# A change to a kernel

A Trainium2 kernel in raw Bass. Each change is traced through the code before it is run; then its result is given, and at the end why.

## The inputs

From the reference program:

~~~python
kernel_name = 'mk_seq_preln_d1_jaxref_r8_666f2c'
~~~

The reference program's inputs, by name, type and shape:

~~~text
L0_attn_x: float32 [4, 1024, 128]
L0_attn_q_w: float32 [128, 128]
L0_attn_k_w: float32 [128, 128]
L0_attn_v_w: float32 [128, 128]
L0_attn_o_w: float32 [128, 128]
L0_ffn_Wqkv: float32 [6, 128, 3072]
L0_ffn_q_scale: float32 [6, 64]
L0_ffn_k_scale: float32 [6, 64]
L0_ffn_Wo: float32 [6, 1024, 128]
L0_ffn_ln_g: float32 [6, 128]
L0_ffn_ln_b: float32 [6, 128]
L0_ffn_W1: float32 [6, 128, 682]
L0_ffn_b1: float32 [6, 682]
L0_ffn_W2: float32 [6, 341, 128]
L0_ffn_b2: float32 [6, 128]
~~~

## The kernel

This version passes the check below. Parts that the changes do not touch are left out, as marked.

~~~python
import numpy as np
import concourse.bass as bass
from concourse import mybir
from contextlib import ExitStack
F32 = mybir.dt.float32
F32R = mybir.dt.float32r
BF16 = mybir.dt.bfloat16
ALU = mybir.AluOpType
ACT = mybir.ActivationFunctionType
X = mybir.AxisListType.X
P = 128
MASKED = -1e26
# ... lines 13 to 16 left out
        self.B, self.L, self.D = x.shape
        self.depth = wqkv.shape[0]
# ... lines 19 to 45 left out
class TokenNorm:
    GROUP = 4
    def __init__(self, nc, ctx, name, x_all, ident, turned_ps):
        def sb(part, shape):
            return ctx.enter_context(nc.sbuf_tensor(f"{name}_{part}", shape, F32))
        self.sems = []
        def sem(part):
            self.sems.append(ctx.enter_context(nc.semaphore(f"{name}_{part}")))
            return self.sems[-1]
        n = self.GROUP
        self.x_all, self.ident, self.ps = x_all, ident, turned_ps
# ... lines 57 to 78 left out
    def tensor(self, pe, t):
        n = self.GROUP
        pe.wait_ge(self.normed, START + n * (t + 1))
        for k in range(n):
            mm = pe.transpose(self.ps[:, k * P:(k + 1) * P], self.xn[:, k, :], self.ident[:, :])
        mm.then_inc(self.turned, 1)
def prepare(nc, g, x_all, va, ident, x, q_w, k_w, v_w, parts_d):
    B, L, D = g.B, g.L, g.D
    HA, HDA = g.a_heads, g.a_hd
    GT = 4 * P
    GROUPS = B * L // GT
    PER = L // GT
    ctx = ExitStack()
    with ctx:
        def sb(name, shape, dt=F32):
            return ctx.enter_context(nc.sbuf_tensor(name, shape, dt))
# ... lines 95 to 97 left out
        def sem(name):
            sems.append(ctx.enter_context(nc.semaphore(name)))
            return sems[-1]
# ... lines 101 to 109 left out
        w_in = sem("a_w_in")
# ... lines 111 to 139 left out
        def _(pe):
            pe.wait_ge(w_in, START + 48)
            with pe.Fori(0, GROUPS) as t:
# ... lines 143 to 148 left out
                for k in range(4):
                    mm = pe.matmul(p_v[:, k * P:(k + 1) * P], xnT[:, k * P:(k + 1) * P], w[:, 2, :], start=True, stop=True)
# ... lines 151 to 187 left out
def hand_over(nc, g, x_all, hT, ident, x1_d):
    GT = 4 * P
    PER = g.L // GT
# ... lines 191 to 219 left out
def causal_attention(nc, g, x_all, va, ident, identb, cmask, o_w, parts_d, bias_d):
    B, L, D = g.B, g.L, g.D
    HA, HDA = g.a_heads, g.a_hd
    NB = L // P
    QUADS = HA // 4
    ROWS = 9 * HDA
    MROW = 96
# ... lines 227 to 230 left out
    HEAD = 6
    TURN_AT = [NPI - 6] * (QUADS - 1) + [NPI - 18]
    ctx = ExitStack()
    with ctx:
        def sb(name, shape, dt=F32):
            return ctx.enter_context(nc.sbuf_tensor(name, shape, dt))
# ... lines 237 to 239 left out
        def sem(name):
            sems.append(ctx.enter_context(nc.semaphore(name)))
            return sems[-1]
# ... lines 243 to 252 left out
        on = sb("on", [P, NB, D])
# ... lines 254 to 322 left out
        def _(pe):
            def max_piece(b, q, n):
# ... lines 325 to 336 left out
                mm = pe.matmul(out, qst[0:MROW, s, h, P * I:P * (I + 1)], kst[0:MROW, s, h, c0:c1],
                               start=True, stop=not diag)
                if diag:
                    mm = pe.matmul(out[:, c1 - c0 - P:c1 - c0], identb[:, :], cmask[:, :], start=False, stop=True)
# ... lines 341 to 346 left out
            def scores_t(b, q, k, h):
# ... lines 348 to 356 left out
                for J, at in PACKS[k]:
                    lo = J * P
                    while lo < L:
# ... lines 360 to 362 left out
                        mm = pe.matmul(p_exp[:, h % 2, o:o + hi - lo], kst[:, s, h, J * P:(J + 1) * P],
                                       qst[:, s, h, lo:hi], start=True, stop=not diag)
                        if diag:
                            mm = pe.matmul(p_exp[:, h % 2, o:o + P], cmask[:, :], identb[:, :],
                                           start=False, stop=True)
                        lo = hi
                mm.then_inc(st_done, 1)
            def pv(b, q, k):
# ... lines 371 to 377 left out
                for J, at in PACKS[k]:
                    for seg in range(2):
                        lo, hi = max(J * P, 512 * seg), 512 * (seg + 1)
                        if lo >= hi:
                            continue
                        for h in range(4):
                            o = at + lo - J * P
                            mm = pe.matmul(p_pv[32 * h:32 * h + HDA + 1, lo:hi], vc[:, J, 4 * q + h, :],
# ... lines 386 to 388 left out
            def turn_o(b, q):
                G = b * QUADS + q
                pe.wait_ge(ot_ok, START + G + 1)
                for i in range(NB):
                    mm = pe.transpose(p_pv[:, i * P:(i + 1) * P], ot[:, i * P:(i + 1) * P], ident[:, :])
                mm.then_inc(ot_turn, 1)
            def turn_all(b):
                pe.wait_ge(on_ok, START + QUADS * (b + 1))
                for i in range(NB):
                    mm = pe.transpose(p_pv[:, i * P:(i + 1) * P], on[:, i, :], ident[:, :])
                mm.then_inc(on_turn, 1)
            def out_proj(b):
                pe.wait_ge(onT_ok, START + b + 1)
                for i in range(NB):
                    mm = pe.matmul(p_pv[:, i * P:(i + 1) * P], onT[:, i * P:(i + 1) * P], wo[:, :], start=True, stop=True)
                mm.then_inc(proj_a, 1)
            def quad(b, q, ahead):
# ... lines 406 to 411 left out
                first, last = HEAD, TURN_AT[q]
# ... lines 413 to 461 left out
        def _(dve):
# ... lines 463 to 469 left out
            def merge(b, q):
# ... lines 471 to 473 left out
                half = 512 // P
# ... lines 475 to 499 left out
            def take_v(b):
                dve.wait_ge(proj_a, START + b)
                dve.sem_inc(dve_gate, 1)
                dve.tensor_copy(vc[:, :, :, :], va[:, bass.ds(b * NB, NB), :, :]).then_inc(v_cur, 1)
            def quad(b, q, ahead):
# ... lines 505 to 509 left out
                if q == QUADS - 1:
# ... lines 511 to 514 left out
                    dve.tensor_tensor(xb, xb, p_pv[:, :].rearrange("p (i n) -> p i n", n=P), ALU.add).then_inc(x1_ok, 1)
# ... lines 516 to 521 left out
            take_v(0)
# ... lines 523 to 529 left out
BASE = 16
NEWTON = 4
def one_newton(dve, y, x, t, step, base):
# ... lines 533 to 536 left out
    dve.scalar_tensor_tensor(y, t, -3.0, y, ALU.add, ALU.mult).then_inc(step, 1)
def deep_layers(nc, g, hT, ident, identb, tables_d, maskt, wqkv, qsc, ksc, wo, ln_g, ln_b, w1, b1, w2, b2):
    B, L, D = g.B, g.L, g.D
    NB, H, HD, CH, W = g.blocks, g.heads, g.hd, g.chunks, g.window
    HALF = HD // 2
    IN = g.inner
    FC = g.fchunks
    F = g.ffn
    GT = 512
    NG = L // GT
    QUAD = P // W
    WIN = 2 * W
    VROWS = 8
    ctx = ExitStack()
    with ctx:
        def sb(name, shape, dt=F32):
            return ctx.enter_context(nc.sbuf_tensor(name, shape, dt))
        def ps(name, shape):
            return ctx.enter_context(nc.psum_tensor(name, shape, F32))
        sems = []
        def sem(name):
# ... lines 558 to 564 stand in the diff
        w1_s = sb("w1_s", [P, 2 * FC, P])
        w2_in = sb("w2_in", [P, FC, D])
        w2_s = sb("w2_s", [P, FC, D])
        vec_in = sb("vec_in", [P, 2 * FC + 3])
        vec = sb("vec", [P, 2 * FC + 3])
# ... lines 570 to 576 stand in the diff
        nx = sb("nx", [P, 2, H])
        nlog = sb("nlog", [P, 2, H])
        nt = sb("nt", [P, 2, H])
        mroot = sb("mroot", [P, 4, GT // P])
        one = sb("one", [P, P])
        ones = sb("ones", [P, P])
        byc = sb("byc", [P, 2, 2, IN])
        bys = sb("bys", [P, 2, IN])
        qkr = sb("qkr", [P, 2, IN])
        v_s = sb("v_s", [P, 2, IN])
# ... lines 587 to 593 stand in the diff
        pT = sb("pT", [P, 2, CH // 2, P])
# ... lines 595 to 605 stand in the diff
        psc = ps("psc", [P, 2, 512])
        ptr = ps("ptr", [P, 2, 512])
        pads = sem("pads")
        w_in = sem("w_in")
        w_qk = sem("w_qk_kept")
        w_v = sem("w_v_kept")
        w_rot = sem("w_rot_kept")
# ... lines 613 to 619 stand in the diff
        rot_q = sem("q_products")
        rot_k = sem("k_products")
        sq_q = sem("q_squared")
# ... lines 623 to 636 left out
        rows = sem("row_sums")
        recip = sem("recip")
        p_normed = sem("p_normed")
        p_turned = sem("p_turned")
# ... lines 641 to 658 left out
        f_xg = sem("f_xg")
        f_gate = sem("f_gate")
        f_a = sem("f_a")
        f_gelu = sem("f_gelu")
        f_u = sem("f_u")
        f_out = sem("f_out")
        f_res = sem("f_res")
# ... lines 666 to 668 left out
        sp_gate = sem("sp_gate")
        block = ctx.enter_context(nc.Block())
        b1v = b1.rearrange("l (s f) -> l s f", s=2)
        LOADS = 2 + 2 * (2 + FC) + 2 + 3 + 2 + 1
# ... lines 673 to 679 left out
        def pb_clear(eng, k, M):
            if k == 0:
                eng.wait_ge(root_step, BASE + NEWTON * M + 1)
            elif k == 1:
                eng.wait_ge(f_u, BASE + FC * M + 1)
            elif k == 2:
                eng.wait_ge(f_u, BASE + FC * M + 3)
            else:
                eng.wait_ge(f_res, BASE + M + 1)
        @block.sync
        def _(sp):
            def load(l):
                sp.dma_start(wqkv_in[:, :], wqkv[l]).then_inc(w_in, 16)
                sp.dma_start(wo_in[:, :, :], wo[l].rearrange("(c p) n -> p c n", p=P)).then_inc(w_in, 16)
                for s in range(2):
                    full = F // P * P
                    sp.dma_start(w1_in[:, s * FC:s * FC + F // P, :],
                                 w1[l, :, s * F:s * F + full].rearrange("d (c f) -> d c f", f=P)).then_inc(w_in, 16)
                    sp.dma_start(w1_in[:, s * FC + F // P, 0:F - full],
                                 w1[l, :, s * F + full:(s + 1) * F]).then_inc(w_in, 16)
                    for c in range(FC):
                        m = min(P, F - c * P)
                        sp.dma_start(vec_in[0:m, s * FC + c:s * FC + c + 1],
                                     b1v[l, s, c * P:c * P + m].unsqueeze(1)).then_inc(w_in, 16)
                sp.dma_start(w2_in[:, 0:F // P, :],
                             w2[l, 0:F // P * P, :].rearrange("(c p) n -> p c n", p=P)).then_inc(w_in, 16)
                sp.dma_start(w2_in[0:F - F // P * P, F // P, :], w2[l, F // P * P:F, :]).then_inc(w_in, 16)
                for i, t in enumerate((ln_g, ln_b, b2)):
                    sp.dma_start(vec_in[:, 2 * FC + i:2 * FC + i + 1], t[l].unsqueeze(1)).then_inc(w_in, 16)
# ... lines 709 to 723 stand in the diff
                sp.sem_inc(sp_gate, 1)
                sp.wait_ge(f_cen, BASE + M - t)
                sp.sem_inc(sp_gate, 1)
                sp.dma_start(fs[0:64, t * GT:(t + 1) * GT], hT[0:64, b, 1 + t * GT:1 + (t + 1) * GT]).then_inc(fs_in, 16)
                lo, hi = t * GT + min(t, 1), min((t + 1) * GT + 1, L)
                sp.dma_start(fs[64:P, lo:hi], hT[64:P, b, lo:hi]).then_inc(fs_in, 16)
            def windows(n, j):
                G = n * NB + j
                now, old, half = j % 2, 1 - j % 2, IN // 2
                sp.wait_ge(v_kept, BASE + 2 * G + 2)
                sp.sem_inc(sp_gate, 1)
                sp.wait_ge(pvd, BASE + 2 * G)
                sp.sem_inc(sp_gate, 1)
                for a in range(2):
                    at, col = 64 * a, slice(a * half, (a + 1) * half)
                    sp.dma_start(v_win[at:at + W, 0, :], v_s[P - W:P, old, col]).then_inc(v_placed, 16)
                    sp.dma_start(v_win[at + W:at + WIN, 0, :], v_s[0:W, now, col]).then_inc(v_placed, 16)
                    sp.dma_start(v_win[at:at + WIN, 2, :], v_s[W:W + WIN, now, col]).then_inc(v_placed, 16)
                sp.dma_start(v_win[WIN:P, 1, :], v_s[0:WIN, now, half:IN]).then_inc(v_placed, 16)
                sp.dma_start(v_win[0:WIN, 3, :], v_s[WIN:P, now, 0:half]).then_inc(v_placed, 16)
            def round_(n, b, before, ahead, first=False, last=False, fetch=None):
                for j in range(NB):
                    windows(n, j)
# ... lines 747 to 757 stand in the diff
                        sp.wait_ge(w_o, BASE + fetch)
                        sp.sem_inc(sp_gate, 1)
                        sp.wait_ge(w_v, BASE + fetch)
                        sp.sem_inc(sp_gate, 1)
                        sp.wait_ge(w_qk, BASE + fetch)
                        sp.sem_inc(sp_gate, 1)
                        sp.wait_ge(w_rot, BASE + fetch)
                        sp.sem_inc(sp_gate, 1)
# ... lines 766 to 772 stand in the diff
                for i in range(B - 2):
                    round_(l * B + i + 1, i + 1, i, i + 2)
                round_(l * B + (B - 1), B - 1, B - 2, 0)
                round_(l * B + B, 0, B - 1, 1, fetch=l + 2)
            l = g.depth - 2
            for i in range(B - 2):
                round_(l * B + i + 1, i + 1, i, i + 2)
            round_(l * B + (B - 1), B - 1, B - 2, 0)
            round_(l * B + B, 0, B - 1, 1)
            l = g.depth - 1
            for i in range(B - 2):
                round_(l * B + i + 1, i + 1, i, i + 2)
            round_(l * B + (B - 1), B - 1, B - 2, None, last=True)
# ... lines 786 to 809 stand in the diff
                    half = t % 2
                    if half == 0:
                        pe.wait_ge(scaled, BASE + 2 * G + part + 1)
# ... lines 813 to 816 left out
                    for c in range(4):
                        s = (half * 4 + c) * P
                        mm = pe.transpose(ptr[:, half, c * P:(c + 1) * P], qkr[:, part, s:s + P], ident[:, :])
                    mm.then_inc(qk_turned, 1)
            def scores(n, j):
# ... lines 822 to 827 left out
                for s in range(2):
                    pe.matmul(psc[:, s, :], identb[:, :], maskt[:, 1 if j == 0 else 0, :], start=True, stop=False,
                              skip_group_check=True)
                k0 = (j % 2) * P
                for p in range(CH):
                    a, pp = p // 4, p % 4
                    at = (2 * pp + a) * WIN
                    for r in range(QUAD):
                        skip = W if j == 0 and r == 0 else 0
                        for s in range(2):
                            mm = pe.matmul(psc[W * r:W * r + W, s, at + skip:at + WIN],
                                           qT[64 * s:64 * s + 64, p, W * r:W * r + W],
                                           kT[64 * s:64 * s + 64, p, k0 + W * r + skip:k0 + W * r + WIN],
                                           start=False, stop=True, skip_group_check=True)
                mm.then_inc(scored, 1)
            def turn_p(n, j, turned):
# ... lines 844 to 846 left out
                    pe.wait_ge(qk_kept, BASE + 4 * C + 8)
                else:
                    pe.wait_ge(o_kept, BASE + 2 * C)
# ... lines 850 to 856 stand in the diff
                pe.wait_ge(p_kept, BASE + 2 * C + 2)
                pe.wait_ge(v_placed, BASE + 16 * VROWS * (C + 1))
                pe.sem_inc(pe_gate, 1)
                for r in range(QUAD):
                    for pp in range(4):
                        for s in range(2):
                            for a in range(2):
# ... lines 864 to 869 left out
                                mm = pe.matmul(ptr[64 * s:64 * s + 64, a, pp * P + W * r:pp * P + W * r + W], v,
                                               pT[at:at + 64, s, pp, W * r:W * r + W], start=True, stop=True,
                                               skip_group_check=True)
                                if r == QUAD - 1 and pp == 3 and s == 1:
                                    mm.then_inc(pvd, 1)
            def out_proj(n, j):
                C = n * NB + j
                for c in range(CH):
                    if c % 4 == 0:
                        pe.wait_ge(o_kept, BASE + 2 * C + 1 + c // 4)
                    mm = pe.matmul(psc[:, 0, 0:P], wo_s[:, c, :], oT[:, c, :], start=(c == 0), stop=(c == CH - 1))
                mm.then_inc(wod, 1)
            def mlp_mean(M, t):
                pe.wait_ge(fs_in, BASE + 32 * (M + 1))
                pe.matmul(pb[:, 0, :], ones[:, :], fs[:, t * GT:(t + 1) * GT], start=True, stop=True).then_inc(f_mean, 1)
            def mlp_var(M, t):
                pe.wait_ge(f_sq, BASE + M + 1)
                for k in range(GT // P):
                    mm = pe.matmul(pb[:, 1, k:k + 1], csq[:, k * P:(k + 1) * P], ones[:, 0:1], start=True, stop=True)
                mm.then_inc(f_var, 1)
            def mlp_spread(M, t):
                pe.wait_ge(f_rstd, BASE + M + 1)
                pe.matmul(pb[:, 1, :], one[:, :], rstd[:, :], start=True, stop=True).then_inc(f_spread, 1)
            def mlp_up(M, t, c):
                for s in (1, 0):
                    if c == 0 and s:
                        pe.wait_ge(f_xg, BASE + M + 1)
                    if c == 2:
                        pe.wait_ge(f_gelu if s else f_u, BASE + FC * M + 2)
                    pe.matmul(pb[:, 1 - s, :], w1_s[:, s * FC + c, :], xg[:, :], start=True, stop=True)\
                        .then_inc(f_gate if s else f_a, 1)
            def mlp_down(M, t):
                for c in range(FC):
                    pe.wait_ge(f_u, BASE + FC * M + FC)
                    mm = pe.matmul(pb[:, 0, :], w2_s[:, c, :], u[:, c, :], start=(c == 0), stop=(c == FC - 1))
                mm.then_inc(f_out, 1)
# ... lines 906 to 917 left out
            def slot(n, j, ahead=True, body=True, behind=True, feed=True, fed=True, swap=None, fresh=None):
# ... lines 919 to 923 left out
                if ahead:
                    if j == NB - 1 and swap is not None:
                        pe.wait_ge(w_qk, BASE + swap + 1)
# ... lines 927 to 968 left out
                if behind:
                    if body:
                        pe.wait_ge(less, BASE + 2 * G + 1)
                    if j == 1 and fresh is not None:
                        pe.wait_ge(w_o, BASE + fresh + 1)
                    out_proj(nc_, jc)
            def round_(n, first=False, last=False, swap=None, fresh=None):
                for j in range(NB):
                    slot(n, j, ahead=not (last and j == NB - 1), behind=not (first and j == 0),
                         feed=not (first and j < 5), fed=not (first and j < 6), swap=swap, fresh=fresh)
            pe.wait_ge(pads, BASE + 1)
            pe.wait_ge(w_qk, BASE + 1)
# ... lines 981 to 995 left out
        def _(act):
            def square(n, j, part):
                A = n * NB + j
                act.wait_ge(rot_k if part else rot_q, BASE + A + 1)
# ... lines 1000 to 1003 left out
            def keep_qk(n, j, part):
                G = n * NB + j
                for t in (2 * part, 2 * part + 1):
                    half = t % 2
# ... lines 1008 to 1010 left out
                    src = ptr[:, half, :].rearrange("p (c n) -> p c n", c=4)
                    if part == 0:
                        op = act.activation(qT[:, 4 * half:4 * half + 4, :], src, ACT.Copy)
                    else:
                        o = W + (j % 2) * P
                        op = act.activation(kT[:, 4 * half:4 * half + 4, o:o + P], src, ACT.Copy)
# ... lines 1017 to 1023 left out
            def keep_halo(n, j):
                G = n * NB + j
                act.wait_ge(qk_kept, BASE + 4 * G + 4)
                act.activation(kT[:, :, 0:W], kT[:, :, 2 * P:2 * P + W], ACT.Copy).then_inc(k_halo, 1)
            def keep_p(n, j):
                C = n * NB + j
                for s in range(2):
                    act.wait_ge(p_turned, BASE + 2 * C + s + 1)
                    act.activation(pT[:, s, :, :].rearrange("p i n -> p (i n)"), ptr[:, s, :],
                                   ACT.Copy).then_inc(p_kept, 1)
            def keep_v(n, j):
                G = n * NB + j
                for c in range(2):
                    act.wait_ge(proj_v, BASE + 2 * G + c + 1)
                    if c == 0:
                        act.wait_ge(v_placed, BASE + 16 * VROWS * G)
                        act.wait_ge(pvd, BASE + 2 * G - 2)
                    act.activation(v_s[:, j % 2, c * 512:(c + 1) * 512], pa[:, c, :], ACT.Copy).then_inc(v_kept, 1)
            def exps(n, j):
# ... lines 1043 to 1049 stand in the diff
                for a in range(2):
                    act.wait_ge(pvd, BASE + 2 * C + a + 1)
                    act.activation(oT[:, 4 * a:4 * a + 4, :].rearrange("p c n -> p (c n)"), ptr[:, a, :],
# ... lines 1053 to 1058 stand in the diff
                act.wait_ge(f_a, BASE + FC * M)
                act.activation(xg[:, :], xn[:, :], ACT.Identity, bias=vec[:, 2 * FC + 1:2 * FC + 2],
                               scale=vec[:, 2 * FC:2 * FC + 1]).then_inc(f_xg, 1)
            def mlp_gelu(M, c):
                act.wait_ge(f_gate, BASE + FC * M + c + 1)
                if c == 0:
                    act.wait_ge(f_out, BASE + M)
                act.activation(gl[:, c, :], pb[:, 0, :], ACT.Gelu,
                               bias=vec[:, FC + c:FC + c + 1]).then_inc(f_gelu, 1)
            def mlp_roots(M):
                act.wait_ge(root_step, BASE + NEWTON * M + 1)
# ... lines 1070 to 1090 stand in the diff
                k, M, t = piece(n, j)
                if body:
                    keep_qk(n, j, 0)
                if ahead:
                    square(na, ja, 0)
                if body:
                    keep_qk(n, j, 1)
                    if j % 2:
                        keep_halo(n, j)
                if ahead:
                    square(na, ja, 1)
                if behind:
# ... lines 1103 to 1108 stand in the diff
                    mlp_square(M)
                if feed and k == 1:
                    mlp_gain(M)
                if feed and k == 2:
                    mlp_gelu(M, 1)
                    if behind:
# ... lines 1115 to 1117 left out
                if body:
                    exps(n, j)
                if behind and not (feed and k == 2):
                    keep_o(nc_, jc)
                if feed and k == 0:
                    mlp_roots(M)
# ... lines 1124 to 1138 stand in the diff
                if fresh is not None and j == 5:
# ... lines 1140 to 1151 stand in the diff
            take_rot(0)
            square(0, 0, 0)
            square(0, 0, 1)
            roots(0, 0)
# ... lines 1156 to 1173 stand in the diff
                A = n * NB + j
                dve.wait_ge(added, BASE + 2 * A - 1 + part)
                dve.wait_ge(scaled, BASE + 2 * A - 3 + part)
                dve.wait_ge(proj_k if part else proj_q, BASE + A + 1)
                bank = pb if part else pa
# ... lines 1179 to 1183 left out
                dve.tensor_tensor(byc[:, j % 2, part, :].rearrange("p (h d) -> p h d", d=HD),
                                  bank[:, :, :].rearrange("p a (h d) -> p (a h) d", d=HD),
                                  rot[:, part, 0, j, :].unsqueeze(1).broadcast_to([P, H, HD]),
                                  ALU.mult).then_inc(rot_k if part else rot_q, 1)
            def sums(n, j, part):
                A = n * NB + j
                dve.wait_ge(sq_k if part else sq_q, BASE + A + 1)
                dve.tensor_reduce(ss[:, part, :], sq[:, part, :].rearrange("p (h d) -> p h d", d=HD), X, ALU.add)\
# ... lines 1192 to 1196 left out
            def norms(n, j):
                A = n * NB + j
                dve.wait_ge(rooted, BASE + A + 1)
                dve.sem_inc(dve_gate, 1)
                one_newton(dve, *[t.rearrange("p a h -> p (a h)") for t in (rn[:, j % 2, :, :], nx[:, :, :], nt[:, :, :])],
                           norm_step, NEWTON * A)
            def maxima(n, j):
                G = n * NB + j
                dve.wait_ge(scored, BASE + G + 1)
                for s in range(2):
                    dve.tensor_reduce(top[:, s, :], psc[:, s, :].rearrange("p (h k) -> p h k", k=WIN), X, ALU.max)\
                        .then_inc(maxed, 1)
            def subtract(n, j):
                G = n * NB + j
# ... lines 1211 to 1225 stand in the diff
                               psumr[:, :, :].rearrange("p s h -> p (s h)")).then_inc(recip, 1)
            def residual(n, b, j):
                C = n * NB + j
                dve.wait_ge(wod, BASE + C + 1)
                h = hT[:, b, 1 + j * P:1 + (j + 1) * P]
# ... lines 1231 to 1237 stand in the diff
                dve.tensor_scalar(mroot[:, 1, :], pb[:, 1, 0:GT // P], 1e-5, None, ALU.add).then_inc(root_step, 1)
            def mlp_deviation(M):
                dve.wait_ge(f_root, BASE + M + 1)
                dve.sem_inc(dve_gate, 1)
                one_newton(dve, mroot[:, 0, :], mroot[:, 1, :], mroot[:, 2, :], root_step, NEWTON * M)
                dve.wait_ge(root_step, BASE + NEWTON * (M + 1))
                dve.sem_inc(dve_gate, 1)
                for k in range(GT // P):
                    op = dve.tensor_scalar(rstd[:, k * P:(k + 1) * P], ident[:, :], mroot[:, 0, k:k + 1], -0.5,
                                           ALU.mult, ALU.mult)
                op.then_inc(f_rstd, 1)
            def mlp_normalise(M):
# ... lines 1250 to 1252 left out
                dve.tensor_tensor(xn[:, :], cen[:, :], pb[:, 1, :], ALU.mult).then_inc(f_xn, 1)
            def mlp_gate(M, c):
                dve.wait_ge(f_a, BASE + FC * M + c + 1)
                dve.wait_ge(f_gelu, BASE + FC * M + c + 1)
                dve.scalar_tensor_tensor(u[:, c, :], pb[:, 1, :], vec[:, c:c + 1], gl[:, c, :],
                                         ALU.add, ALU.mult).then_inc(f_u, 1)
            def mlp_residual(M, b, t):
                dve.wait_ge(f_out, BASE + M + 1)
                h = hT[:, b, 1 + t * GT:1 + (t + 1) * GT]
                dve.scalar_tensor_tensor(h, pb[:, 0, :], vec[:, 2 * FC + 2:2 * FC + 3], h,
                                         ALU.add, ALU.add).then_inc(f_res, 1)
# ... lines 1264 to 1278 left out
            def slot(n, j, b, before, ahead=True, body=True, behind=True, feed=True, swap=None, fresh=None):
                na, ja = (n, j + 1) if j + 1 < NB else (n + 1, 0)
                nc_, jc = (n, j - 1) if j > 0 else (n - 1, NB - 1)
                k, M, t = piece(n, j)
                bm = b if j >= 5 else before
                if ahead:
                    if swap is not None and j == 7:
                        dve.wait_ge(w_rot, BASE + swap + 1)
                    rotary(na, ja, 0)
                    rotary(na, ja, 1)
                    sums(na, ja, 0)
                    sums(na, ja, 1)
                    floors(na, ja)
                if feed and k == 1:
                    mlp_deviation(M)
                if body:
                    maxima(n, j)
                if feed:
                    mlp(k, M, bm, t, 0)
                if body:
                    subtract(n, j)
                if ahead:
                    norms(na, ja)
                if body and k != 2:
                    weigh(n, j)
                if feed:
                    if j == 6 and fresh is not None:
                        dve.wait_ge(w_mlp, BASE + fresh + 1)
                    mlp(k, M, bm, t, 1)
                if behind:
                    residual(nc_, before if j == 0 else b, jc)
                if body and k == 2:
                    weigh(n, j)
            def round_(n, b, before, first=False, last=False, swap=None, fresh=None):
                for j in range(NB):
                    slot(n, j, b, before, ahead=not (last and j == NB - 1), behind=not (first and j == 0),
                         feed=not (first and j < 5), swap=swap, fresh=fresh)
# ... lines 1316 to 1331 left out
            round_(0, 0, None, first=True, fresh=0)
            for l in range(g.depth - 1):
                for i in range(B - 2):
                    round_(l * B + i + 1, i + 1, i)
                round_(l * B + (B - 1), B - 1, B - 2, swap=l + 1)
                round_(l * B + B, 0, B - 1, fresh=l + 1)
            l = g.depth - 1
            for i in range(B - 2):
                round_(l * B + i + 1, i + 1, i)
            round_(l * B + (B - 1), B - 1, B - 2, last=True)
            for j in range(5):
                slot(g.depth * B, j, None, B - 1, ahead=False, body=False, behind=j == 0)
        @block.gpsimd
        def _(pool):
            for s in sems:
                pool.sem_inc(s, BASE)
            def add(n, j, part):
                A = n * NB + j
                pool.wait_ge(rot_k if part else rot_q, BASE + A + 1)
                pool.tensor_tensor(byc[:, j % 2, part, :], byc[:, j % 2, part, :], bys[:, part, :], ALU.add).then_inc(added, 1)
# ... lines 1352 to 1357 left out
                                   byc[:, j % 2, part, :].rearrange("p (h d) -> p h d", d=HD),
                                   rn[:, j % 2, part, :].unsqueeze(2).broadcast_to([P, H, HD]),
                                   ALU.mult).then_inc(scaled, 1)
# ... lines 1361 to 1369 stand in the diff
                s = scl_in[:, i, :].rearrange("p (s d) -> p s d", s=2)
                pool.tensor_tensor(rot_next[:, i, 0, :, :], rot_next[:, i, 0, :, :],
                                   scl_in[:, i, :].unsqueeze(1).broadcast_to([P, NB, HD]), ALU.mult).then_inc(tabled, 1)
                for a in range(2):
# ... lines 1374 to 1410 stand in the diff
    GROUPS = g.B * PER
    ctx = ExitStack()
    with ctx:
        x1 = ctx.enter_context(nc.sbuf_tensor("x1_back", [P, GROUPS, GT], F32))
        p_out = ctx.enter_context(nc.psum_tensor("p_out", [P, 2, GT], F32))
# ... lines 1416 to 1421 left out
        def _(sp):
            sp.dma_start(x1[:, :, :].rearrange("p g n -> p (g n)"), x1_d.rearrange("p k d -> p (k d)")).then_inc(loaded, 16)
            for t in range(GROUPS):
                b, h = t // PER, t % PER
                sp.wait_ge(summed, t + 1)
                sp.dma_start(out[b, h * GT:(h + 1) * GT, :].rearrange("(k p) d -> p k d", p=P),
# ... lines 1428 to 1430 left out
        def _(pe):
            for t in range(GROUPS):
                if t >= 2:
                    pe.wait_ge(summed, t - 1)
                for k in range(4):
                    o = 1 + (t % PER) * GT + k * P
                    mm = pe.transpose(p_out[:, t % 2, k * P:(k + 1) * P], hT[:, t // PER, o:o + P], ident[:, :])
                mm.then_inc(turned, 1)
        @block.vector
        def _(dve):
            dve.wait_ge(loaded, 16)
            for t in range(GROUPS):
                dve.wait_ge(turned, t + 1)
                dve.tensor_tensor(x1[:, t, :], x1[:, t, :], p_out[:, t % 2, :], ALU.add).then_inc(summed, 1)
def build(nc, x, q_w, k_w, v_w, o_w, wqkv, qsc, ksc, wo, ln_g, ln_b, w1, b1, w2, b2,
          identity, identity_b, causal, bias, window_mask, rotary, out):
    g = Geometry(x, wqkv, qsc, w1, wo)
    parts_d = nc.dram_tensor("qk_parts", [g.B, 2, 3, g.D, g.L], BF16, kind="Internal").ap()
    x1_d = nc.dram_tensor("x1_kept", [P, g.B * g.blocks, g.D], F32, kind="Internal").ap()
    ctx = ExitStack()
    with ctx:
        def sb(name, shape, dt=F32):
            return ctx.enter_context(nc.sbuf_tensor(name, shape, dt))
        hT = sb("h_t", [P, g.B, 1 + g.L])
        ident = sb("ident", [P, P])
# ... lines 1456 to 1482 left out
def _alibi_rows(heads, length):
# ... lines 1484 to 1486 left out
    at = [(pos // 8 * 8).astype(np.float32), (pos % 8).astype(np.float32)]
    rows = np.zeros((heads, 2, 12, length), _bf16())
# ... lines 1489 to 1495 left out
def _rotary(length, hd, window, qk_scale):
    half = np.arange(0, hd, 2, dtype=np.float32)
# ... lines 1498 to 1506 left out
def _window_mask(window, heads):
    q = np.arange(P)[:, None] % window
    k = np.arange(2 * window)[None, :]
    seen = (k >= q) & (k <= q + window)
    first = seen & ((np.arange(P)[:, None] >= window) | (k >= window))
    both = np.stack([np.tile(np.where(m, 0.0, MASKED), (1, heads // 2)) for m in (seen, first)], 1)
# ... lines 1513 to 1538 left out
~~~

## The check

Each version is built for the chip and then run in the instruction-level simulator with its race detector on. The run must end, and the outputs must be finite and agree with the reference within bounds. A version can fail by a data race, a semaphore race, a deadlock, NaN or inf, wrong values, a read of memory that it has not written, or a refusal by the build. The simulator fills memory that was never written with NaN and refuses most reads of bytes that still belong to an earlier tile. The race detector takes semaphore waits and drains, with what follows from them, as order. Queue order serves between TensorE's matmuls and transposes, except in the row-tile case below; on another engine it does not order a compute instruction's write after an earlier compute instruction's read, whatever the distance. It also counts as data races, when nothing orders them, two engines on one PSUM bank and 32-partition quadrant, reads included; two matmuls from different row tiles of one tiling mode into one bank and quadrant; and two Pool instructions in which different Q7 cores both read or both write the same 16 partitions, the cores being counted from each operand's start partition. A wait on an engine's compute instruction covers its earlier compute instructions. Most reads of SBUF or PSUM bytes last written under another tensor's name are refused, padding included.

## Change 1, to the kernel above

~~~diff
--- before.py
+++ after.py
@@ -558,7 +558,8 @@
             sems.append(ctx.enter_context(nc.semaphore(name)))
             return sems[-1]
         wqkv_in = sb("wqkv_in", [P, 3 * IN])
-        wqkv_s = sb("wqkv_s", [P, 3 * IN])
+        w_hi = sb("w_hi", [P, 3 * IN], F32R)
+        w_lo = sb("w_lo", [P, 3 * IN], F32R)
         wo_in = sb("wo_in", [P, CH, D])
         wo_s = sb("wo_s", [P, CH, D])
         w1_in = sb("w1_in", [P, 2 * FC, P])
@@ -570,7 +571,8 @@
         scl_in = sb("scl_in", [P, 2, HD])
         rot_next = sb("rot_next", [P, 2, 2, NB, HD])
         rot = sb("rot", [P, 2, 2, NB, HD])
-        xs = sb("xs", [P, L])
+        xs_hi = sb("xs_hi", [P, L], F32R)
+        xs_lo = sb("xs_lo", [P, L], F32R)
         sq = sb("sq", [P, 2, IN])
         ss = sb("ss", [P, 2, H])
         rn = sb("rn", [P, 2, 2, H])
@@ -587,7 +589,7 @@
         v_win = sb("v_win", [P, QUAD, IN // 2])
         qT = sb("qT", [P, CH, P])
         kT = sb("kT", [P, CH, W + 2 * P])
-        pr = sb("pr", [P, 2, 2, CH, WIN])
+        pr = sb("pr", [P, 2, CH, WIN])
         top = sb("top", [P, 2, CH])
         psumr = sb("psumr", [P, 2, CH])
         rsum = sb("rsum", [P, 2, CH])
@@ -595,11 +597,11 @@
         oT = sb("oT", [P, CH, P])
         fs = sb("fs", [P, L])
         cen = sb("cen", [P, GT])
-        csq = sb("csq", [P, GT])
-        rstd = sb("rstd", [P, GT])
         xn = cen
-        xg = sb("xg", [P, GT])
+        xg = cen
         gl = sb("gl", [P, FC, GT])
+        csq = gl[:, 0, :]
+        rstd = gl[:, 1, :]
         u = gl
         pa = ps("pa", [P, 2, 512])
         pb = ps("pb", [P, 2, 512])
@@ -613,7 +615,10 @@
         w_o = sem("w_o_kept")
         w_mlp = sem("w_mlp_kept")
         tabled = sem("tables_scaled")
-        xs_in = sem("xs_in")
+        xs_top = sem("xs_high_part")
+        xs_in = sem("xs_low_part")
+        w_top_qk = sem("w_qk_high_part")
+        w_top_v = sem("w_v_high_part")
         proj_q = sem("q_projected")
         proj_k = sem("k_projected")
         proj_v = sem("v_projected")
@@ -709,15 +714,6 @@
                 for i, t in enumerate((qsc, ksc)):
                     sp.dma_start(scl_in[:, i, :], t[l].partition_broadcast(P)).then_inc(w_in, 16)
                 sp.dma_start(rot_next[:, :, :, :, :], tables_d).then_inc(w_in, 16)
-            def shifted(n, b, half):
-                sp.wait_ge(f_res, BASE + 2 * n - 6)
-                sp.sem_inc(sp_gate, 1)
-                sp.wait_ge(proj_v, BASE + 2 * NB * n - (NB if half == 0 else 0))
-                sp.sem_inc(sp_gate, 1)
-                for s in range(2):
-                    lo, off = 64 * s, 1 - s + half * GT
-                    sp.dma_start(xs[lo:lo + 64, half * GT:(half + 1) * GT],
-                                 hT[lo:lo + 64, b, off:off + GT]).then_inc(xs_in, 16)
             def mlp_shift(n, b, t):
                 M = n * NG + t
                 sp.wait_ge(resid, BASE + NB * n + (t + 1) * (NB // NG))
@@ -747,11 +743,8 @@
                     if j == 0:
                         if not first:
                             mlp_shift(n - 1, before, 1)
-                        shifted(n, b, 1)
                     if j == 4:
                         mlp_shift(n, b, 0)
-                        if not last:
-                            shifted(n + 1, ahead, 0)
                     if j == 6 and fetch is not None:
                         sp.wait_ge(w_mlp, BASE + fetch)
                         sp.sem_inc(sp_gate, 1)
@@ -766,7 +759,6 @@
                         load(fetch)
             sp.wait_ge(pads, BASE + 1)
             load(0)
-            shifted(0, 0, 0)
             sp.wait_ge(w_mlp, BASE + 1)
             round_(0, 0, None, 1, first=True, fetch=1)
             for l in range(g.depth - 2):
@@ -786,24 +778,27 @@
             mlp_shift(l * B + (B - 1), B - 1, 1)
         @block.tensor
         def _(pe):
+            def product(out, j, col):
+                tok, cols = slice(j * P, (j + 1) * P), slice(col, col + 512)
+                pe.matmul(out, xs_hi[:, tok], w_hi[:, cols], start=True, stop=False)
+                pe.matmul(out, xs_hi[:, tok], w_lo[:, cols], start=False, stop=False)
+                return pe.matmul(out, xs_lo[:, tok], w_hi[:, cols], start=False, stop=True)
             def project_q(n, j):
                 A = n * NB + j
                 pe.wait_ge(v_kept, BASE + 2 * A - 2)
                 if j % 4 == 0:
-                    pe.wait_ge(xs_in, BASE + 64 * n + 32 + 8 * j)
+                    pe.wait_ge(xs_in, BASE + 4 * n + 2 + j // 2)
                 for c in range(2):
-                    mm = pe.matmul(pa[:, c, :], xs[:, j * P:(j + 1) * P], wqkv_s[:, c * 512:(c + 1) * 512], start=True, stop=True)
+                    mm = product(pa[:, c, :], j, c * 512)
                 mm.then_inc(proj_q, 1)
             def project_k(n, j):
                 for c in range(2):
-                    mm = pe.matmul(pb[:, c, :], xs[:, j * P:(j + 1) * P], wqkv_s[:, IN + c * 512:IN + (c + 1) * 512],
-                                   start=True, stop=True)
+                    mm = product(pb[:, c, :], j, IN + c * 512)
                 mm.then_inc(proj_k, 1)
             def project_v(n, j):
                 G = n * NB + j
                 for c in range(2):
-                    pe.matmul(pa[:, c, :], xs[:, j * P:(j + 1) * P], wqkv_s[:, 2 * IN + c * 512:2 * IN + (c + 1) * 512],
-                              start=True, stop=True).then_inc(proj_v, 1)
+                    product(pa[:, c, :], j, 2 * IN + c * 512).then_inc(proj_v, 1)
             def turn_qk(n, j, part):
                 G = n * NB + j
                 for t in (2 * part, 2 * part + 1):
@@ -850,7 +845,7 @@
                 for s in range(2):
                     for i in range(4):
                         mm = pe.transpose(ptr[:, s, i * P:(i + 1) * P],
-                                          pr[:, j % 2, s, 2 * i:2 * i + 2, :].rearrange("p a k -> p (a k)"), ident[:, :])
+                                          pr[:, s, 2 * i:2 * i + 2, :].rearrange("p a k -> p (a k)"), ident[:, :])
                     mm.then_inc(p_turned, 1)
             def values(n, j):
                 C = n * NB + j
@@ -1043,7 +1038,7 @@
                 G = n * NB + j
                 for s in range(2):
                     act.wait_ge(less, BASE + 2 * G + s + 1)
-                    p = pr[:, j % 2, s, :, :].rearrange("p a k -> p (a k)")
+                    p = pr[:, s, :, :].rearrange("p a k -> p (a k)")
                     act.activation(p, p, ACT.Exp).then_inc(exped, 1)
             def keep_o(n, j):
                 C = n * NB + j
@@ -1053,6 +1048,7 @@
                                    ACT.Copy).then_inc(o_kept, 1)
             def mlp_square(M):
                 act.wait_ge(f_cen, BASE + M + 1)
+                act.wait_ge(f_out, BASE + M)
                 act.activation(csq[:, :], cen[:, :], ACT.Square).then_inc(f_sq, 1)
             def mlp_gain(M):
                 act.wait_ge(f_xn, BASE + M + 1)
@@ -1070,21 +1066,28 @@
                 act.activation(mroot[:, 3, :], mroot[:, 1, :], ACT.Ln).then_inc(f_log, 1)
                 act.wait_ge(f_log, BASE + M + 1)
                 act.activation(mroot[:, 0, :], mroot[:, 3, :], ACT.Exp, scale=-0.5).then_inc(f_root, 1)
+            def take_x(n, b, half):
+                act.wait_ge(f_res, BASE + 2 * n - 6)
+                act.wait_ge(proj_v, BASE + 2 * NB * n - (NB if half == 0 else 0))
+                for s in range(2):
+                    lo, off = 64 * s, 1 - s + half * GT
+                    act.activation(xs_hi[lo:lo + 64, half * GT:(half + 1) * GT], hT[lo:lo + 64, b, off:off + GT],
+                                   ACT.Copy).then_inc(xs_top, 1)
             def take_qk(l):
-                act.activation(wqkv_s[:, 0:2 * IN], wqkv_in[:, 0:2 * IN], ACT.Copy).then_inc(w_qk, 1)
+                act.activation(w_hi[:, 0:2 * IN], wqkv_in[:, 0:2 * IN], ACT.Copy).then_inc(w_top_qk, 1)
             def take_rot(l):
                 act.wait_ge(tabled, BASE + TABLES * (l + 1))
                 act.activation(rot[:, :, :, :, :].rearrange("p a b c d -> p (a b c d)"),
                                rot_next[:, :, :, :, :].rearrange("p a b c d -> p (a b c d)"), ACT.Copy).then_inc(w_rot, 1)
             def take_v(l):
-                act.activation(wqkv_s[:, 2 * IN:3 * IN], wqkv_in[:, 2 * IN:3 * IN], ACT.Copy).then_inc(w_v, 1)
+                act.activation(w_hi[:, 2 * IN:3 * IN], wqkv_in[:, 2 * IN:3 * IN], ACT.Copy).then_inc(w_top_v, 1)
             def take_o(l):
                 act.activation(wo_s[:, :, :], wo_in[:, :, :], ACT.Copy).then_inc(w_o, 1)
             def take_mlp(l):
                 act.activation(w1_s[:, :, :], w1_in[:, :, :], ACT.Copy)
                 act.activation(w2_s[:, :, :], w2_in[:, :, :], ACT.Copy)
                 act.activation(vec[:, :], vec_in[:, :], ACT.Copy).then_inc(w_mlp, 1)
-            def slot(n, j, ahead=True, body=True, behind=True, feed=True, swap=None, fresh=None):
+            def slot(n, j, b, following, ahead=True, body=True, behind=True, feed=True, swap=None, fresh=None):
                 G = n * NB + j
                 na, ja = (n, j + 1) if j + 1 < NB else (n + 1, 0)
                 nc_, jc = (n, j - 1) if j > 0 else (n - 1, NB - 1)
@@ -1103,6 +1106,19 @@
                     keep_p(nc_, jc)
                 if body:
                     keep_v(n, j)
+                if swap is not None and j == 6:
+                    act.wait_ge(w_in, BASE + 16 * LOADS * (swap + 1))
+                    act.wait_ge(proj_k, BASE + G + 2)
+                    take_qk(swap)
+                    act.wait_ge(rot_k, BASE + G + 2)
+                    take_rot(swap)
+                if swap is not None and j == 7:
+                    act.wait_ge(proj_v, BASE + 2 * G + 2)
+                    take_v(swap)
+                if body and j == 0:
+                    take_x(n, b, 1)
+                if body and j == 4 and following is not None:
+                    take_x(n + 1, following, 0)
                 if ahead:
                     roots(na, ja)
                 if feed and k == 0:
@@ -1124,15 +1140,6 @@
                 if feed and k == 1:
                     mlp_gelu(M, 0)
                     act.preload_act_table_set("natural_log_exp_and_others")
-                if swap is not None and j == 6:
-                    act.wait_ge(w_in, BASE + 16 * LOADS * (swap + 1))
-                    act.wait_ge(proj_k, BASE + G + 2)
-                    take_qk(swap)
-                    act.wait_ge(rot_k, BASE + G + 2)
-                    take_rot(swap)
-                if swap is not None and j == 7:
-                    act.wait_ge(proj_v, BASE + 2 * G + 2)
-                    take_v(swap)
                 if fresh is not None and j == 0:
                     act.wait_ge(wod, BASE + G)
                     take_o(fresh)
@@ -1140,12 +1147,13 @@
                     act.wait_ge(f_res, BASE + 2 * n)
                     take_mlp(fresh)
                     act.wait_ge(w_mlp, BASE + fresh + 1)
-            def round_(n, first=False, last=False, swap=None, fresh=None):
+            def round_(n, b, following, first=False, last=False, swap=None, fresh=None):
                 for j in range(NB):
-                    slot(n, j, ahead=not (last and j == NB - 1), behind=not (first and j == 0),
+                    slot(n, j, b, following, ahead=not (last and j == NB - 1), behind=not (first and j == 0),
                          feed=not (first and j < 5), swap=swap, fresh=fresh)
             act.preload_act_table_set("natural_log_exp_and_others")
             act.wait_ge(pads, BASE + 1)
+            take_x(0, 0, 0)
             act.wait_ge(w_in, BASE + 16 * LOADS)
             take_qk(0)
             take_v(0)
@@ -1156,18 +1164,18 @@
             take_o(0)
             take_mlp(0)
             act.wait_ge(w_mlp, BASE + 1)
-            round_(0, first=True)
+            round_(0, 0, 1, first=True)
             for l in range(g.depth - 1):
                 for i in range(B - 2):
-                    round_(l * B + i + 1)
-                round_(l * B + (B - 1), swap=l + 1)
-                round_(l * B + B, fresh=l + 1)
+                    round_(l * B + i + 1, i + 1, i + 2)
+                round_(l * B + (B - 1), B - 1, 0, swap=l + 1)
+                round_(l * B + B, 0, 1, fresh=l + 1)
             l = g.depth - 1
             for i in range(B - 2):
-                round_(l * B + i + 1)
-            round_(l * B + (B - 1), last=True)
+                round_(l * B + i + 1, i + 1, i + 2)
+            round_(l * B + (B - 1), B - 1, None, last=True)
             for j in range(5):
-                slot(g.depth * B, j, ahead=False, body=False, behind=j == 0)
+                slot(g.depth * B, j, None, None, ahead=False, body=False, behind=j == 0)
         @block.vector
         def _(dve):
             def rotary(n, j, part):
@@ -1211,15 +1219,15 @@
                 for s in range(2):
                     dve.wait_ge(maxed, BASE + 2 * G + s + 1)
                     if s == 0:
-                        dve.wait_ge(p_turned, BASE + 2 * G - 2)
-                    dve.tensor_tensor(pr[:, j % 2, s, :, :], psc[:, s, :].rearrange("p (h k) -> p h k", k=WIN),
+                        dve.wait_ge(p_turned, BASE + 2 * G)
+                    dve.tensor_tensor(pr[:, s, :, :], psc[:, s, :].rearrange("p (h k) -> p h k", k=WIN),
                                       top[:, s, :].unsqueeze(2).broadcast_to([P, CH, WIN]),
                                       ALU.subtract).then_inc(less, 1)
             def weigh(n, j):
                 G = n * NB + j
                 dve.wait_ge(exped, BASE + 2 * G + 2)
                 dve.tensor_reduce(psumr[:, :, :].rearrange("p s h -> p (s h)"),
-                                  pr[:, j % 2, :, :, :].rearrange("p s h k -> p (s h) k"), X, ALU.add).then_inc(rows, 1)
+                                  pr[:, :, :, :].rearrange("p s h k -> p (s h) k"), X, ALU.add).then_inc(rows, 1)
                 dve.wait_ge(rows, BASE + G + 1)
                 dve.wait_ge(p_normed, BASE + G)
                 dve.reciprocal(rsum[:, :, :].rearrange("p s h -> p (s h)"),
@@ -1231,7 +1239,7 @@
                 dve.tensor_tensor(h, h, psc[:, 0, 0:P], ALU.add).then_inc(resid, 1)
             def mlp_centre(M, t):
                 dve.wait_ge(f_mean, BASE + M + 1)
-                dve.wait_ge(f_xg, BASE + M)
+                dve.wait_ge(f_a, BASE + FC * M)
                 dve.tensor_tensor(cen[:, :], fs[:, t * GT:(t + 1) * GT], pb[:, 0, :], ALU.subtract).then_inc(f_cen, 1)
             def mlp_floor(M):
                 dve.wait_ge(f_var, BASE + M + 1)
@@ -1361,9 +1369,25 @@
             def normalise(n, j):
                 G = n * NB + j
                 pool.wait_ge(recip, BASE + G + 1)
-                p = pr[:, j % 2, :, :, :].rearrange("p s h k -> p (s h) k")
+                p = pr[:, :, :, :].rearrange("p s h k -> p (s h) k")
                 pool.tensor_tensor(p, p, rsum[:, :, :].rearrange("p s h -> p (s h)").unsqueeze(2).broadcast_to([P, H, WIN]),
                                    ALU.mult).then_inc(p_normed, 1)
+            def rest_x(n, b, half):
+                for s in range(2):
+                    lo, off = 64 * s, 1 - s + half * GT
+                    pool.wait_ge(xs_top, BASE + 4 * n + 2 * half + s + 1)
+                    pool.tensor_tensor(xs_lo[lo:lo + 64, half * GT:(half + 1) * GT], hT[lo:lo + 64, b, off:off + GT],
+                                       xs_hi[lo:lo + 64, half * GT:(half + 1) * GT].bitcast(F32),
+                                       ALU.subtract).then_inc(xs_in, 1)
+                    pool.wait_ge(xs_in, BASE + 4 * n + 2 * half + s + 1)
+            def rest_qk(l):
+                pool.wait_ge(w_top_qk, BASE + l + 1)
+                pool.tensor_tensor(w_lo[:, 0:2 * IN], wqkv_in[:, 0:2 * IN], w_hi[:, 0:2 * IN].bitcast(F32),
+                                   ALU.subtract).then_inc(w_qk, 1)
+            def rest_v(l):
+                pool.wait_ge(w_top_v, BASE + l + 1)
+                pool.tensor_tensor(w_lo[:, 2 * IN:3 * IN], wqkv_in[:, 2 * IN:3 * IN], w_hi[:, 2 * IN:3 * IN].bitcast(F32),
+                                   ALU.subtract).then_inc(w_v, 1)
             def tables(l, i):
                 if i == 0:
                     pool.wait_ge(w_in, BASE + 16 * LOADS * (l + 1))
@@ -1374,37 +1398,48 @@
                     o = slice(a * HALF, (a + 1) * HALF)
                     pool.tensor_tensor(rot_next[:, i, 1, :, o], rot_next[:, i, 1, :, o],
                                        s[:, 1 - a, :].unsqueeze(1).broadcast_to([P, NB, HALF]), ALU.mult).then_inc(tabled, 1)
-            def slot(n, j, ahead=True, swap=None):
+            def slot(n, j, b, following, ahead=True, swap=None):
                 na, ja = (n, j + 1) if j + 1 < NB else (n + 1, 0)
                 if ahead:
                     add(na, ja, 0)
                     add(na, ja, 1)
-                if swap is not None and j in (2, 4):
-                    tables(swap, j // 2 - 1)
+                if swap is not None and j in (2, 3):
+                    tables(swap, j - 2)
+                if swap is not None and j == 6:
+                    rest_qk(swap)
+                if swap is not None and j == 7:
+                    rest_v(swap)
+                if j == 0:
+                    rest_x(n, b, 1)
+                if j == 4 and following is not None:
+                    rest_x(n + 1, following, 0)
                 if ahead:
                     scale(na, ja, 0)
                     scale(na, ja, 1)
                 normalise(n, j)
-            def round_(n, last=False, swap=None):
+            def round_(n, b, following, last=False, swap=None):
                 for j in range(NB):
-                    slot(n, j, ahead=not (last and j == NB - 1), swap=swap)
+                    slot(n, j, b, following, ahead=not (last and j == NB - 1), swap=swap)
             pool.wait_ge(pads, BASE + 1)
+            rest_x(0, 0, 0)
+            rest_qk(0)
+            rest_v(0)
             tables(0, 0)
             tables(0, 1)
             add(0, 0, 0)
             add(0, 0, 1)
             scale(0, 0, 0)
             scale(0, 0, 1)
-            round_(0)
+            round_(0, 0, 1)
             for l in range(g.depth - 1):
                 for i in range(B - 2):
-                    round_(l * B + i + 1)
-                round_(l * B + (B - 1), swap=l + 1)
-                round_(l * B + B)
+                    round_(l * B + i + 1, i + 1, i + 2)
+                round_(l * B + (B - 1), B - 1, 0, swap=l + 1)
+                round_(l * B + B, 0, 1)
             l = g.depth - 1
             for i in range(B - 2):
-                round_(l * B + i + 1)
-            round_(l * B + (B - 1), last=True)
+                round_(l * B + i + 1, i + 1, i + 2)
+            round_(l * B + (B - 1), B - 1, None, last=True)
 def finish(nc, g, hT, ident, x1_d, out):
     GT = 4 * P
     PER = g.L // GT
~~~

### Trace

1. The hunks in order.
- `wqkv_s` becomes `w_hi`, `w_lo` (F32R), and `xs` becomes `xs_hi`, `xs_lo`.
- `pr` loses its two-slot dimension.
- `xg` aliases `cen`. `csq` and `rstd` alias `gl[:, 0, :]` and `gl[:, 1, :]`.
- Semaphores `xs_top`, `w_top_qk`, `w_top_v` are added, and `xs_in` now counts by 1.
- SP loses `shifted`.
- PE's projections become three matmuls into `pa` or `pb`, and the `xs_in` threshold changes.
- `turn_p`, `exps`, `subtract`, `weigh` and `normalise` use the single `pr`.
- `mlp_square` gains a wait on `f_out`, and `mlp_centre` waits on `f_a`.
- ACT gains `take_x`, and the swap copies move ahead of `roots`.
- Pool gains `rest_x`, `rest_qk`, `rest_v`. The second table moves from slot 4 to slot 3.

2. Space. IN = 1024, from two 512-column projections. W = 32 and CH = 8, since `psc` holds CH*WIN = 512. Growth is 12 KiB of weights and 4 KiB of xs. Savings are 4 KiB of `pr`, 4 KiB of `csq` and `rstd`, and 2 KiB of `xg`, so the net is +6 KiB per partition. FC is 3, but the earlier allocations and the tensors in left-out lines give no total.

3. Matmul legality. `product` issues start=True, False, False into one 512-word bank. K is 128, M is 128 and N is 512. The first matmul clears the bank's bits, and the next two add, as the Trainium skill's PSUM page states for `first_mm`. Both operands are F32R and are written as F32R outputs by ACT or Pool, so the rounded values are those read. hi·hi + hi·lo + lo·hi drops only lo·lo, which is small. Pool touches SBUF only.

4. Do the xs counts agree? `rest_x` raises `xs_in` twice per half. Round n half 0 reaches 4n+2 and half 1 reaches 4n+4. `project_q` waits for `4 * n + 2 + j // 2`: 4n+2 at j=0 and 4n+4 at j=4. For n=0 these are BASE+2 and BASE+4; for n=5 they are BASE+22 and BASE+24. `xs_top` follows 4n+2half+s+1, with ACT as its only incrementer after BASE. Call sites match: `take_x(0,0,0)` against `rest_x(0,0,0)`, then slots 0 and 4 of each round. Round B-1 passes following 0 when another layer follows and None in the last round, on both engines.

5. Is xs overwritten while PE still reads it? At slot 0 of round n, half 1 waits `proj_v` ≥ BASE+16n, after V(n-1,7), its last reader. At slot 4, half 0 of round n+1 waits BASE+16n+8, after V(n,3). Pool's `xs_lo` write follows `xs_top`, hence the same wait. Pool's old read of `xs_hi` precedes the PE work through `xs_in`. Both waits are already satisfied after `keep_v`, which asks for a higher `proj_v`.

6. hT. `take_x` waits `f_res` ≥ BASE+2n-6. With four batches that is the end of both MLP halves of round n-4. Later DVE writes need a path from the ACT and Pool reads. The closest is half 1, whose shifted rows read column 512, while `residual(n,b,3)` writes columns 385 to 512. That residual waits `wod`, raised by PE in slot 4 after `project_q(n,4)` in slot 3, which waited `xs_in` ≥ 4n+4. The chain closes. For n=0, half 0 runs after `pads`, and hT stands under its own name from the earlier phase.

7. Pool cores. For s=1 the operands start at partition 64, so cores 0 to 3 serve 64 to 127. The preceding full-width `add` used cores 4 to 7 there. Is that a conflict? Between them stands `pool.wait_ge(xs_in, ... + s + 1)` for s=0, which covers earlier Pool work. Another such wait follows s=1 before `scale` or `tables`. For s=0 the partition-to-core map equals the full-width one. Closed.

8. Weights. At slot 6, `take_qk` waits `proj_k` ≥ G+2, the projection of block 7. ACT's `square(na, ja, 1)` has already waited for `rot_k` of that block, so neither that wait nor `take_rot`'s can close a new cycle. Tables are ready from Pool slots 2 and 3. `rest_qk` then waits `w_top_qk` and raises `w_qk`. PE's project for the next round waits `w_qk` ≥ swap+1, covering `w_hi` transitively. `rest_v` waits for V(n,7). That needs no Pool work later than `add` in slot 7: `scale` of block 7 and `normalise` of block 6 belong to slot 6. SP's reload waits `w_qk` and `w_v`, now raised after Pool's read of `wqkv_in`, which itself follows ACT's. At the start, ACT does x, qk, v and then rot, while Pool does x, qk, v and then tables, so there is no cycle.

9. Single `pr`. `subtract(G)` waits `p_turned` ≥ 2G, both transposes of block G-1. Those follow `p_normed` of G-1, so exp, weigh and normalise are done too. Could this deadlock? `turn_p(G-1)` needs `weigh(G-1)`, which DVE issues in slot G-1 even when k=2. `out_proj(G-1)` needs `less` of G, but it also consumes `oT`, made from the turned block, so it comes after `turn_p`. The PE slot order in lines 927 to 968 is left out. ACT puts `keep_p(G-1)` ahead of its MLP pieces of that slot, so any PE MLP step depending on those pieces must already follow the turn. The remaining DVE-only dependencies on PE are not fully printed; this leaves a small doubt.

10. `gl` aliases. `csq` is written after `f_out` ≥ BASE+M, so `mlp_down(M-1)` has read `u`. That wait adds no cycle: `f_cen(M)` follows `mlp_mean`, which writes the `pb[:, 0]` bank used by `mlp_down(M-1)`. `rstd` is written after `f_root`, behind that same ACT wait. Gelu c=0 overwrites `csq` after `f_gate`, and PE's variance matmuls come before it. Gelu c=1 likewise follows `mlp_spread`, the reader of `rstd`. `csq[:, k*P:...]` slices an access pattern of [P, GT], with valid shapes.

11. `cen` = `xn` = `xg`. `mlp_gain` works in place with identical indices. `mlp_up` waits `f_xg`. The next `mlp_centre` waits `f_a` ≥ BASE+3M, all a-branch matmuls of M-1; the s=1 matmul precedes s=0 for each c, so gate reads are covered. For M=0 it is BASE. FC = 3 agrees with `pb_clear`'s `FC * M + 3`.

12. Weighing. No printed line leaves a race or a mismatched count. The riskiest new access is `rest_x`'s upper half: its core mapping is closed by the `xs_in` self-waits, and its hT read by `xs_in`, then PE, then `wod`. Residual doubts are the unseen PE order around the single `pr`, and the SBUF total. The forecast is that the version passes.

Verdict before the run: it passes the check (chance of passing: 77 in 100).

### Result

The version passed the check. It also gave the right result on a Trainium2 chip.

## Why change 1 passed

A near version failed with a data race:

~~~text
RaceCondition: Serialization hazard (Pool instruction with Q7 core 0 reading SBUF partitions 64-79 then Pool instruction with Q7 core 4 reading SBUF partitions 64-79): the earlier instruction is Pool instruction #9 and engine Pool is only synchronized with Pool instructions through #6 when the current instruction issues; two Q7 cores both reading, or both writing, the same 16 SBUF partitions at the same time can corrupt data and hang the Pool engine (seen on trn2 hardware). Make the Pool engine wait for the earlier instruction's completion before it issues the current one.
Earlier instruction:
[cut]
~~~

From that version to this one:

~~~diff
--- before.py
+++ after.py
@@ -1380,4 +1380,5 @@
                                        xs_hi[lo:lo + 64, half * GT:(half + 1) * GT].bitcast(F32),
                                        ALU.subtract).then_inc(xs_in, 1)
+                    pool.wait_ge(xs_in, BASE + 4 * n + 2 * half + s + 1)
             def rest_qk(l):
                 pool.wait_ge(w_top_qk, BASE + l + 1)
~~~

The most delicate new access is the `s=1` pass of `rest_x`. Its operands start at partition 64, so Q7 core 0 serves partitions 64-79. In a full-width Pool instruction, core 4 serves them. Pool queue order does not separate the cores: the Trainium skill's GPSIMD page says consecutive Pool instructions are no barrier between them.

The only line that differs in the near version is `pool.wait_ge(xs_in, BASE + 4 * n + 2 * half + s + 1)`. Its message reports core 0 reading 64-79, then core 4 reading the same, with Pool synchronized only through #6 while the earlier instruction is #9. That order fits a start-64 subtraction followed by a start-0 operation, likely `rest_x(0, 0, 0)` with `s=1` and then `rest_qk(0)`; the cut message does not name the lines. The wait on `w_top_qk` does not help, since ACT's `take_qk(0)` never waits for that subtraction.

In this version each subtraction increments `xs_in` and Pool waits for that count. The `s=0` wait also covers the earlier full-width `add` before `s=1` starts, and the `s=1` wait holds back the next full-width instruction. The rule on two cores and the same 16 partitions comes from the message.

The `xs_in` counts fit: half 0 ends at `4n+2` and half 1 at `4n+4`, the two values `project_q` waits for.

The trace in hindsight. Step 7 decided it: it closes both directions of the core change with the `xs_in` self-waits. It names "`scale` or `tables`" as what follows `s=1`, but omits `rest_qk(0)` at startup, the likely partner in the near version's message; the same wait covers it. 

Step 9 rested partly on PE lines left out, and step 2 could not form a total; FC = 3 and four batches were inferred. The result settles the doubts about the PE order around the single `pr` and about SBUF space: the build fitted and the run ended.

To carry over. When a Pool instruction starting at partition 64 is placed among full-width ones, check for a wait on Pool's own completion or an explicit drain both before it and after it; a wait on another engine's semaphore helps only if that engine had waited, itself or through other engines, for the Pool instruction or a later Pool compute instruction.
